# A change to a kernel

A Trainium2 kernel in raw Bass. Each change is traced through the code before it is run; then its result is given, and at the end why.

## The inputs

From the reference program:

~~~python
kernel_name = 'mk_macaron_d1_jaxref_r8_4f13b4'
~~~

The reference program's inputs, by name, type and shape:

~~~text
L0_attn_x: float32 [4, 1024, 128]
L0_attn_Wq: float32 [128, 128]
L0_attn_Wk: float32 [128, 128]
L0_attn_Wv: float32 [128, 128]
L0_attn_Wo: float32 [128, 128]
L0_attn_gamma: float32 [128]
L0_attn_beta: float32 [128]
L0_attn_Wg1: float32 [128, 8]
L0_attn_Wg2: float32 [8, 128]
L0_ffn_Wr: float32 [8, 128]
L0_ffn_br: float32 [8]
L0_ffn_W1: float32 [8, 512, 128]
L0_ffn_b1: float32 [8, 512]
L0_ffn_W2: float32 [8, 128, 512]
L0_ffn_b2: float32 [8, 128]
~~~

## The kernel

This version passes the check below. Parts that the changes do not touch are left out, as marked.

~~~python
from collections import namedtuple
from contextlib import ExitStack
import numpy as np
import concourse.bass as bass
from concourse import mybir
F32 = mybir.dt.float32
BF16 = mybir.dt.bfloat16
I32 = mybir.dt.int32
ALU = mybir.AluOpType
ACT = mybir.ActivationFunctionType
AX_X = mybir.AxisListType.X
P = 128
BATCH, SEQ, D = 4, 1024, 128
STEPS = SEQ // P
TOKEN_TILES = BATCH * STEPS
EXPERTS, FF = 8, 512
FB = FF // P
GROUPS = 2
GROUP_STEPS = STEPS // GROUPS
GROUP_TILES = TOKEN_TILES // GROUPS
SLOT_TILES = GROUP_TILES + EXPERTS - 1
# ... lines 22 to 25 left out
HEADS = 16
HD = D // HEADS
PAIRS = HEADS // 2
UH = HD * HD
# ... lines 30 to 36 stand in the diff
                      ("upper", P), ("ones", P), ("not_first", EXPERTS * GROUP_TILES),
                      ("prefer", EXPERTS), ("slot_tile", SLOT_TILES), ("token", TOKEN_TILES)):
    CONST[_name] = (_at, _width)
    _at += _width
# ... lines 41 to 46 left out
def step(k, it=0):
    return Step(2 * it + k, it + k // 2, k % 2)
def slot(k, it=0):
    return Slot(ROLL * it + k, ROLL // SLOT_BUFS * it + k // SLOT_BUFS, k % SLOT_BUFS, k % 2)
def wait(eng, sem, value):
    if isinstance(value, int) and value <= 0:
        return
    eng.wait_ge(sem, value)
def rolled(eng, body, first, loop_from, loop_to, end, by=2, edge=lambda: None):
    rounds = (loop_to - loop_from) // by
    for k in range(first, loop_from):
        body(k)
    with eng.Fori(0, rounds) as it:
        edge()
        for k in range(loop_from, loop_from + by):
            body(k, it)
    edge()
    for k in range(loop_from + rounds * by, end):
        body(k)
# ... lines 66 to 76 left out
        self.eng, self.sem, self.k = eng, sem, 0
# ... lines 78 to 81 left out
def build(nc, x, w1t, bias, w2t, wrt, br, wqkv, wg1t, wg2, wo, gamma, beta, decay, const, out):
    with ExitStack() as ctx:
        def sb(name, shape, dt=F32):
            return ctx.enter_context(nc.sbuf_tensor(name, shape, dt))
        def pb(name, shape=(P, 512)):
            return ctx.enter_context(nc.psum_tensor(name, list(shape), F32))
        def sem(name):
            return ctx.enter_context(nc.semaphore(name))
# ... lines 90 to 92 left out
        res = sb("res", [P, TOKEN_TILES * D])
# ... lines 94 to 106 left out
        gb_sb = sb("gb_sb", [P, 2])
        upper_bf = sb("upper_bf", [P, P], BF16)
        ones_bf = sb("ones_bf", [P, P], BF16)
        xn = [sb(f"xn{i}", [P, BATCH * D]) for i in range(2)]
        xnT = [sb(f"xnT{i}", [P, BATCH * P]) for i in range(2)]
        rn = [sb(f"rn{i}", [P, BATCH * D]) for i in range(2)]
        rnT = [sb(f"rnT{i}", [P, BATCH * P]) for i in range(2)]
        qkv = [sb(f"qkv{i}", [P, BATCH * 3 * D]) for i in range(2)]
# ... lines 115 to 119 left out
        kd = [sb(f"kd{i}", [P, BATCH * D]) for i in range(2)]
        qdT = [sb(f"qdT{i}", [P, BATCH * P]) for i in range(2)]
        qS = [sb(f"qS{i}", [P, 512]) for i in range(3)]
        o_in = sb("o_in", [P, BATCH * D])
        o_all = sb("o_all", [P, BATCH * D])
        o_n = sb("o_n", [P, BATCH * D])
        o_nT = sb("o_nT", [P, BATCH * P])
# ... lines 127 to 132 stand in the diff
        logits = sb("logits", [P, TOKEN_TILES * EXPERTS])
        onehot = sb("onehot", [P, GROUP_TILES * EXPERTS])
        onehot_bf = sb("onehot_bf", [P, GROUP_TILES * EXPERTS], BF16)
        total = sb("total", [P, GROUP_TILES * EXPERTS])
        upto = sb("upto", [P, GROUP_TILES * EXPERTS])
        place = sb("place", [P, GROUP_TILES * EXPERTS])
        pick = place
        best = sb("best", [P, GROUP_TILES])
# ... lines 141 to 151 left out
        AHEAD, OUTPUT, ROUTED = 0, BATCH, 2 * BATCH
        LN_W = max(3 * BATCH, GROUP_TILES)
        st = sb("st", [P, LN_W, 6])
        mean2, var, yy, tt, uu = (sb(n, [P, LN_W]) for n in ("mean2", "var", "yy", "tt", "uu"))
        rstd = [sb(f"rstd{i}", [P, LN_W]) for i in range(2)]
        shift = [sb(f"shift{i}", [P, LN_W]) for i in range(2)]
        bank = [pb(f"bank{i}") for i in range(8)]
        def cst(name, rows=P):
            a, w = CONST[name]
            return const_sb[0:rows, a:a + w]
        ident = cst("ident")
        per_batch = lambda ap, w=D: ap.rearrange("p (b d) -> p b d", b=BATCH)
        of_step = lambda t, s, w=BATCH * D: t[:, bass.ds(s.n * w, w)]
        x_loaded = [sem(f"x_loaded{c}") for c in range(STEPS)]
        const_loaded, decay_loaded = sem("const_loaded"), sem("decay_loaded")
        router_loaded, attn_w_loaded, expert_w_loaded = sem("router_loaded"), sem("attn_w_loaded"), sem("expert_w_loaded")
        zeroed, slots_cleared = sem("zeroed"), sem("slots_cleared")
        bf_ready, wg_ready, wg_copied = sem("bf_ready"), sem("wg_ready"), sem("wg_copied")
        token_ready, no_token, tokens_cleared = sem("token_ready"), sem("no_token"), sem("tokens_cleared")
        by_layer = lambda name: [sem(f"{name}{l}") for l in range(LAYERS)]
        by_unit = lambda name: [sem(f"{name}{u}") for u in range(UNITS)]
        rn_done, rnT_ready, rnT_copied, rows_kept = sem("rn_done"), sem("rnT_ready"), sem("rnT_copied"), sem("rows_kept")
        logits_ready, logits_added = sem("logits_ready"), sem("logits_added")
        logits_added0 = [sem(f"logits_added0_{g}") for g in range(GROUPS)]
        ln_chain0 = [sem(f"ln_chain0_{g}") for g in range(GROUPS)]
        route_chain, onehot_ready, counts_ready, counts_read, slots_known, owners_known = (
            by_unit("route_chain"), by_unit("onehot_ready"), by_unit("counts_ready"), by_unit("counts_read"),
            by_unit("slots_known"), by_unit("owners_known"))
        rows_sorted, tokens_sorted, tokens_loaded, fetched = (
            by_unit("rows_sorted"), by_unit("tokens_sorted"), by_unit("tokens_loaded"), by_unit("fetched"))
        slot_loaded = [[sem(f"slot_loaded{l}_{b}") for b in range(SLOT_BUFS)] for l in range(LAYERS)]
# ... lines 183 to 185 left out
        y_stored = [sem(f"y_stored{g}") for g in range(GROUPS)]
        res_stored, y_scattered = sem("res_stored"), sem("y_scattered")
        ln_chain, ln_ready, xn_done, xnT_ready, xnT_copied = (
            sem("ln_chain"), sem("ln_ready"), sem("xn_done"), sem("xnT_ready"), sem("xnT_copied"))
        qkv_ready, qkv_done, gate_ready, gate_done = sem("qkv_ready"), sem("qkv_done"), sem("gate_ready"), sem("gate_done")
        outer_done, kd_done, qT_ready, qdT_done = sem("outer_done"), sem("kd_done"), sem("qT_ready"), sem("qdT_done")
        state_ready, qS_done, o_in_done = sem("state_ready"), sem("qS_done"), sem("o_in_done")
        inter_ready, o_done, delta_ready, delta_masked, carry_done = (
            sem("inter_ready"), sem("o_done"), sem("delta_ready"), sem("delta_masked"), sem("carry_done"))
# ... lines 195 to 207 stand in the diff
            x_v = x.rearrange("(b c p) d -> p c b d", b=BATCH, p=P)
            out_v = out.rearrange("(b c p) d -> p c b d", b=BATCH, p=P)
            res_v = res[:, :].rearrange("p (c b d) -> p c b d", c=STEPS, b=BATCH)
            for c in range(STEPS):
# ... lines 212 to 221 left out
            def experts(l):
                def load(s, g):
                    wait(sp, slotT_ready[l], s.n - SLOT_BUFS + 1)
                    sp.dma_start(slot_x[s.buf], slots_in[g][bass.ds((s.n - g * SLOT_TILES) * P, P), :]).then_inc(slot_loaded[l][s.buf], 16)
                def store(t, g):
                    sp.wait_ge(b2_added[l], t + 1)
                    sp.dma_start(slots_out[g][bass.ds((t - g * SLOT_TILES) * P, P), :],
                                 slot_y[:, bass.ds(t * D, D)]).then_inc(y_stored[g], 16)
# ... lines 230 to 235 left out
                def load_tokens(g):
                    u = GROUPS * l + g
                    sp.wait_ge(tokens_sorted[u], 16 * GROUP_TILES)
# ... lines 239 to 241 left out
                sp.wait_ge(rows_sorted[GROUPS * l], 16 * GROUP_TILES)
                rolled(sp, move, -AHEAD_LOADS, SLOT_BUFS, SLOT_TILES - AHEAD_LOADS, SLOT_TILES - AHEAD_LOADS, by=ROLL)
                sp.wait_ge(rows_sorted[GROUPS * l + 1], 16 * GROUP_TILES)
# ... lines 245 to 249 left out
            for c in range(STEPS):
                sp.wait_ge(res_done, c + 1)
                sp.dma_start(out_v[:, c], res_v[:, c]).then_inc(res_stored, 16)
            sp.wait_ge(on_done, BATCH * STEPS)
            experts(1)
            sp.wait_ge(res_stored, 16 * STEPS)
            sp.wait_ge(y_scattered, 16 * LAYER_TILES)
        @block.gpsimd
# ... lines 258 to 263 stand in the diff
                if u < GROUPS:
                    pool.wait_ge(slots_cleared, 16 * GROUPS)
                for t in range(GROUP_TILES):
                    at = (u % GROUPS * GROUP_TILES + t) * D
                    pool.indirect_dma_start(
                        slots_in[u % GROUPS], bass.IndirectOffsetOnAxis(ap=slot_of[u][:, t:t + 1], axis=0),
# ... lines 270 to 278 left out
            def fetch(g, first, end):
                pool.wait_ge(y_stored[g], 16 * SLOT_TILES)
                for t in range(first, end):
                    at = (g * GROUP_TILES + t) * D
                    pool.indirect_dma_start(
                        res[:, at:at + D], None, slots_out[g],
                        bass.IndirectOffsetOnAxis(ap=slot_of[g][:, t:t + 1], axis=0),
                        compute_op=ALU.add).then_inc(fetched[g], 16)
            def scatter(g):
                pool.wait_ge(res_stored, 16 * STEPS)
                pool.wait_ge(tokens_loaded[GROUPS + g], 16)
                for t in range(g * SLOT_TILES, (g + 1) * SLOT_TILES):
                    pool.wait_ge(b2_added[1], t + 1)
                    pool.indirect_dma_start(
# ... lines 293 to 298 stand in the diff
                wait(pool, state_ready, PAIRS * (n - 1))
                for h in range(2):
                    for b in range(BATCH):
                        w = HEADS // 2
                        at = b * 3 * D + h * w * HD
                        k_ = qkv[par][:, at + D:at + D + w * HD].unsqueeze(2).to_broadcast([P, w * HD, HD])
                        v_ = (qkv[par][:, at + 2 * D:at + 2 * D + w * HD].rearrange("p (h e) -> p h e", e=HD)
                              .unsqueeze(2).to_broadcast([P, w, HD, HD]))
                        u_ = outer[par][:, b * UW + h * w * UH:b * UW + (h + 1) * w * UH]
                        last = pool.tensor_tensor(u_.rearrange("p (h d e) -> p h d e", d=HD, e=HD),
                                                  k_.rearrange("p (h d) e -> p h d e", d=HD), v_, ALU.mult)
                    last.then_inc(outer_done, 1)
            sort_rows(0)
            sort_rows(1)
            fetch(0, 0, GROUP_TILES)
            share = GROUP_TILES // 4
            for n in range(STEPS):
                if n == 0:
                    pool.wait_ge(y_stored[1], 16 * SLOT_TILES)
# ... lines 318 to 323 stand in the diff
            sort_tokens(3)
            for g in range(GROUPS):
                scatter(g)
        @block.scalar
        def _(act):
# ... lines 329 to 331 left out
            act.wait_ge(x_loaded[GROUP_STEPS - 1], 16)
            act.dma_start(w1_sb[:, :], w1t).then_inc(expert_w_loaded, 16)
            act.dma_start(biases[:, :], bias.partition_broadcast(P)).then_inc(expert_w_loaded, 16)
            act.dma_start(w2_sb[:, :], w2t).then_inc(expert_w_loaded, 16)
            for dst, src in ((wqkv_sb, wqkv), (wo_sb, wo), (wg1_sb, wg1t), (wg2_sb, wg2)):
                act.dma_start(dst[:, :], src).then_inc(attn_w_loaded, 16)
            act.dma_start(gb_sb[:, 0:1], gamma).then_inc(attn_w_loaded, 16)
            act.dma_start(gb_sb[:, 1:2], beta).then_inc(attn_w_loaded, 16)
            act.dma_start(decay_sb[:, :], decay).then_inc(decay_loaded, 16)
            def normalise(dst, src, par, col, done):
                for b in range(BATCH):
                    nc.scalar.activation(dst[:, b * D:(b + 1) * D], src(b), ACT.Identity,
                                         bias=shift[par][:, col + b:col + b + 1],
                                         scale=rstd[par][:, col + b:col + b + 1]).then_inc(done, 1)
            res_tile = lambda s: lambda b: res[:, bass.ds(s.n * BATCH * D + b * D, D)]
            def route_copy(r, par, src):
                act.wait_ge(rnT_ready, r + 1)
                wait(act, logits_ready, r - 1)
                nc.scalar.activation(rnT[par][:, :], src[:, :], ACT.Copy).then_inc(rnT_copied, 1)
            def expert_pass(l):
                def slotT_copy(t, par):
                    act.wait_ge(slotT_ready[l], t + 1)
                    wait(act, up_done[l], t - 1)
                    nc.scalar.activation(slotT[par], bank[par][:, 0:P], ACT.Copy).then_inc(slotT_copied[l], 1)
                def relu_copy(t, par):
                    act.wait_ge(hT_ready[l], t + 1)
                    wait(act, down_done[l], t - 1)
                    nc.scalar.activation(h_T[par][:, :], bank[4 + par][:, :], ACT.Relu).then_inc(hT_copied[l], 1)
# ... lines 360 to 364 left out
                rolled(act, copies, 0, 4, LAYER_TILES, LAYER_TILES + 2)
            def attn_front(s):
                act.wait_ge(xnT_ready, s.n + 1)
                wait(act, gate_ready, s.n - 1)
# ... lines 369 to 374 stand in the diff
                    nc.scalar.activation(qkv[s.par][:, b * 3 * D:(b + 1) * 3 * D], bank[3 + b % 2][:, 0:3 * D],
                                         ACT.Silu).then_inc(qkv_done, 1)
            def gate_tanh(s):
# ... lines 378 to 411 stand in the diff
                    at = slice((r * BATCH + b) * D, (r * BATCH + b + 1) * D)
                    last = nc.scalar.activation(normed[:, at], res[:, at], ACT.Identity, bias=shift[1][:, t:t + 1],
                                                scale=rstd[1][:, t:t + 1])
                last.then_inc(rows_kept, 1)
            for r in range(GROUP_STEPS):
                route_copy(r, r % 2, bank[r % 2])
            act.wait_ge(ln_chain0[1], SMALL + 2)
            act.wait_ge(rows_kept, GROUP_STEPS)
            normalise_step(GROUP_STEPS)
            for r in range(GROUP_STEPS, STEPS):
                if r + 1 < STEPS:
                    normalise_step(r + 1)
                route_copy(r, r % 2, bank[r % 2])
            act.wait_ge(wg_ready, 1)
# ... lines 426 to 432 stand in the diff
            def tile_stats(col, src, tiles=BATCH):
                for b in range(tiles):
                    last = nc.vector.bn_stats(st[:, col + b, :], src(b))
                return last
            def small(i, lo, hi, par, chain, base, ready):
                c = slice(lo, hi)
                stt = nc.vector.scalar_tensor_tensor
# ... lines 440 to 467 stand in the diff
                    r = g * GROUP_STEPS + c
                    dve.wait_ge(x_loaded[r], 16)
                    last = tile_stats(c * BATCH, lambda b: res[:, (r * BATCH + b) * D:(r * BATCH + b + 1) * D])
                last.then_inc(ln_chain0[g], 1)
                for i in range(SMALL + 1):
                    small(i, 0, GROUP_TILES, g, ln_chain0[g], 0, ln_chain0[g])
            def normalise_first_group():
                dve.wait_ge(ln_chain0[0], SMALL + 2)
                for t in range(GROUP_TILES):
                    ins = nc.vector.tensor_scalar(normed[:, t * D:(t + 1) * D], res[:, t * D:(t + 1) * D], rstd[0][:, t:t + 1],
                                                  shift[0][:, t:t + 1], ALU.mult, ALU.add)
                    if t % BATCH == BATCH - 1:
                        ins.then_inc(rows_kept, 1)
            def add_router_bias(at, src, tiles, added):
                n = tiles * EXPERTS
                nc.vector.tensor_tensor(
                    logits[:, bass.ds(at, n)].rearrange("p (b e) -> p b e", e=EXPERTS),
                    src[:, 0:n].rearrange("p (b e) -> p b e", e=EXPERTS),
                    br_sb[:, :].unsqueeze(1).to_broadcast([P, tiles, EXPERTS]), ALU.add).then_inc(added, 1)
# ... lines 487 to 541 left out
            def route(u):
                for part in (route_choose, route_read_counts, route_count, route_place, route_owners):
                    part(u)
            def expert_pass(l):
                experts = Experts(dve, owner_bias[l], (EXPERTS - 1) * BIAS_W)
                def add_b1(t, par, e):
                    dve.wait_ge(up_done[l], t + 1)
                    wait(dve, hT_ready[l], t - 1)
                    nc.vector.tensor_tensor(h_pre[par][:, :], bank[2 + par][:, :], biases[:, bass.ds(e, FF)],
                                            ALU.add).then_inc(b1_added[l], 1)
                def add_b2(t, par, e):
                    dve.wait_ge(down_done[l], t + 1)
                    nc.vector.scalar_tensor_tensor(out=slot_y[:, bass.ds(t * D, D)], in0=bank[6 + par][:, 0:D], scalar=0.5,
                                                   in1=biases[:, bass.ds(e + FF, D)], op0=ALU.mult,
                                                   op1=ALU.add).then_inc(b2_added[l], 1)
# ... lines 557 to 568 left out
                           COUNTS_AT + 3: route_place, COUNTS_AT + 4: route_owners}
                dve.wait_ge(owners_known[GROUPS * l], 1)
                rolled(dve, sums, 0, FIRST_ROLL, SLOT_TILES, SLOT_TILES - 3, by=ROLL, edge=experts.forget)
                dve.wait_ge(owners_known[GROUPS * l + 1], 1)
# ... lines 573 to 584 stand in the diff
                                        cst("decay_q").unsqueeze(1).to_broadcast([P, BATCH, P]),
                                        ALU.mult).then_inc(qdT_done, 1)
            def times_q(s, h):
                q_ = qkv[s.par][:, :].rearrange("p (b w) -> p b w", b=BATCH)
                wait(dve, o_in_done, PAIRS * s.n + h - 2)
                dve.wait_ge(state_ready, PAIRS * s.n + h + 1)
                q2 = q_[:, :, h * 2 * HD:(h + 1) * 2 * HD].unsqueeze(3).to_broadcast([P, BATCH, 2 * HD, HD])
                nc.vector.tensor_tensor(qS[h % 3][:, :].rearrange("p (b a e) -> p b a e", b=BATCH, e=HD),
                                        bank[h % 3][:, :].rearrange("p (b a e) -> p b a e", b=BATCH, e=HD),
                                        q2, ALU.mult).then_inc(qS_done, 1)
            def sum_d(s, h):
                dve.wait_ge(qS_done, PAIRS * s.n + h + 1)
                w = BATCH * 2 * HD
                nc.vector.tensor_reduce(o_in[:, h * w:(h + 1) * w].rearrange("p (a e) -> p a e", e=HD),
                                        qS[h % 3][:, :].rearrange("p (a d e) -> p a e d", d=HD, e=HD),
                                        AX_X, ALU.add).then_inc(o_in_done, 1)
            def join(s):
                dve.wait_ge(inter_ready, s.n + 1)
                dve.wait_ge(o_in_done, PAIRS * (s.n + 1))
                wait(dve, on_done, BATCH * s.n)
                w2 = 2 * HD
                nc.vector.tensor_tensor(
                    o_all[:, :].rearrange("p (b h w) -> p b h w", b=BATCH, w=w2),
                    bank[7][:, :].rearrange("p (b h w) -> p b h w", b=BATCH, w=w2),
# ... lines 609 to 621 stand in the diff
                wait(dve, wo_ready, s.n)
                nc.vector.scalar_tensor_tensor(out=o_gT[:, :], in0=gateT[s.par][:, :], scalar=1.0, in1=o_nT[:, :],
                                               op0=ALU.add, op1=ALU.mult).then_inc(gated, 1)
            def residual(s):
# ... lines 626 to 654 stand in the diff
                        small_steps(1)
                        if h + 1 < PAIRS:
                            times_q(here, h + 1)
                        small_steps(1)
# ... lines 659 to 680 stand in the diff
            normalise_first_group()
            route_stats(1)
            for g in range(GROUPS):
                dve.wait_ge(logits_ready, (g + 1) * GROUP_STEPS)
                add_router_bias(g * GROUP_TILES * EXPERTS, bank[4 + g], GROUP_TILES, logits_added0[g])
                route(g)
            dve.wait_ge(expert_w_loaded, 48)
            b2_ = biases[:, :].rearrange("p (e w) -> p e w", e=EXPERTS)[:, :, FF:BIAS_W]
            nc.vector.tensor_scalar(b2_, b2_, 0.5, None, ALU.mult).then_inc(b2_halved, 1)
# ... lines 690 to 703 stand in the diff
            mm = nc.tensor.matmul
            def transpose4(dst, src, done):
                for b in range(BATCH):
                    last = nc.tensor.transpose(dst[:, b * P:(b + 1) * P], src(b), ident)
                last.then_inc(done, 1)
            def route_product(r, par, dst, at):
                pe.wait_ge(rnT_copied, r + 1)
                for b in range(BATCH):
                    last = mm(dst[:, at + b * EXPERTS:at + (b + 1) * EXPERTS], rnT[par][:, b * P:(b + 1) * P], wr_sb[:, :],
                              start=True, stop=True)
                last.then_inc(logits_ready, 1)
            def route_counts(u):
                pe.wait_ge(onehot_ready[u], 1)
                n = GROUP_TILES * EXPERTS
                mm(counts(u)[:, 0:n], upper_bf[:, :], onehot_bf[:, :], start=True, stop=True)
                mm(counts(u)[:, n:2 * n], ones_bf[:, :], onehot_bf[:, :], start=True, stop=True).then_inc(counts_ready[u], 1)
            def expert_pass(l):
                experts = Experts(pe, owner[l], (EXPERTS - 1) * FF)
                def slot_transpose(s):
                    pe.wait_ge(slot_loaded[l][s.buf], 16 * (s.round + 1))
                    wait(pe, slotT_copied[l], s.n - 1)
                    nc.tensor.transpose(bank[s.par][:, 0:P], slot_x[s.buf], ident).then_inc(slotT_ready[l], 1)
                def up(s, e):
                    pe.wait_ge(slotT_copied[l], s.n + 1)
                    wait(pe, b1_added[l], s.n - 1)
                    mm(bank[2 + s.par][:, :], slotT[s.par], w1_sb[:, bass.ds(e, FF)],
                       start=True, stop=True).then_inc(up_done[l], 1)
                def h_transpose(s):
                    pe.wait_ge(b1_added[l], s.n + 1)
                    wait(pe, hT_copied[l], s.n - 1)
                    for f in range(FB):
                        last = nc.tensor.transpose(bank[4 + s.par][:, f * P:(f + 1) * P],
                                                   h_pre[s.par][:, f * P:(f + 1) * P], ident)
                    last.then_inc(hT_ready[l], 1)
                def down(s, e):
                    pe.wait_ge(hT_copied[l], s.n + 1)
                    wait(pe, b2_added[l], s.n - 1)
                    for f in range(FB):
                        last = mm(bank[6 + s.par][:, 0:D], h_T[s.par][:, f * P:(f + 1) * P],
                                  w2_sb[:, bass.ds(e + f * D, D)], start=(f == 0), stop=(f == FB - 1))
                    last.then_inc(down_done[l], 1)
                def stages(k, it=0):
# ... lines 746 to 755 left out
                    if l == 1 and k == COUNTS_AT + 1:
                        pe.wait_ge(counts_read[3], 1)
                    if 0 <= k - 2:
                        down(slot(k - 2, it), e_down)
                    if l == 1 and k == COUNTS_AT:
                        route_counts(3)
                pe.wait_ge(owners_known[GROUPS * l], 1)
                rolled(pe, stages, -1, FIRST_ROLL, SLOT_TILES, SLOT_TILES - 3, by=ROLL, edge=experts.forget)
                pe.wait_ge(owners_known[GROUPS * l + 1], 1)
                rolled(pe, stages, SLOT_TILES - 3, SLOT_TILES - 3, LAYER_TILES - 1, LAYER_TILES + 2, by=ROLL, edge=experts.forget)
# ... lines 766 to 780 stand in the diff
                wait(pe, delta_masked, s.n)
                mm(bank[6][:, :], wg_sb[:, :], xnT[s.par][:, :], start=True, stop=True).then_inc(gate_ready, 1)
            def state_product(s, h):
                pe.wait_ge(outer_done, 2 * s.n + 1 + h // (PAIRS // 2))
                before = PAIRS * s.n + h - 3 if h >= 3 else PAIRS * (s.n - 1) + 6 + h if h < 2 else PAIRS * (s.n - 1) + 5
                wait(pe, qS_done, before + 1)
                for a in range(2):
                    u = outer[s.par][:, :].rearrange("p (b w) -> p b w", b=BATCH)[:, :, (2 * h + a) * UH:(2 * h + a + 1) * UH]
                    to = bank[h % 3][:, :].rearrange("p (b a w) -> p b a w", b=BATCH, a=2)[:, :, a, :]
                    last = mm(to, decay_sb[:, (2 * h + a) * P:(2 * h + a + 1) * P], u, start=True, stop=True)
                last.then_inc(state_ready, 1)
            def inter_product(s):
                pe.wait_ge(qdT_done, s.n + 1)
                pe.wait_ge(carry_done, s.n + 1)
                wait(pe, res_done, s.n - 1)
                for b in range(BATCH):
                    last = mm(bank[7][:, b * D:(b + 1) * D], qdT[s.par][:, b * P:(b + 1) * P], carry[:, b * D:(b + 1) * D],
                              start=True, stop=True)
                last.then_inc(inter_ready, 1)
            def carry_product(s):
                pe.wait_ge(kd_done, s.n + 1)
                pe.wait_ge(gate_done, s.n + 1)
                for b in range(BATCH):
                    v_ = qkv[s.par][:, b * 3 * D + 2 * D:(b + 1) * 3 * D]
                    last = mm(bank[6][:, b * D:(b + 1) * D], kd[s.par][:, b * D:(b + 1) * D], v_, start=True, stop=True)
                last.then_inc(delta_ready, 1)
# ... lines 807 to 853 stand in the diff
                for k in range(GROUP_STEPS + 1):
                    r = g * GROUP_STEPS + k
                    if k < GROUP_STEPS:
                        pe.wait_ge(rows_kept, r + 1)
                        wait(pe, rnT_copied, r - 1)
                        transpose4(bank[r % 2], lambda b: normed[:, (r * BATCH + b) * D:(r * BATCH + b + 1) * D], rnT_ready)
                    if k >= 1:
                        route_product(r - 1, (r - 1) % 2, bank[4 + g], (k - 1) * BATCH * EXPERTS)
                if g == 0:
                    pe.wait_ge(bf_ready, 1)
                    route_counts(0)
            pe.wait_ge(counts_read[0], 1)
            route_counts(1)
            pe.wait_ge(counts_read[1], 1)
            pe.wait_ge(attn_w_loaded, 16 * 6)
            mm(bank[7][:, 0:D], wg1_sb[:, :], wg2_sb[:, :], start=True, stop=True).then_inc(wg_ready, 1)
            pe.wait_ge(expert_w_loaded, 48)
# ... lines 871 to 882 stand in the diff
    s = np.array([start * start ** i for i in range(HEADS)], dtype=np.float32)
    return (s * np.float32(1.0 + 1e-05)).astype(np.float64)
def constants():
    s, i = head_slopes(), np.arange(P, dtype=np.float64)
    diff = i[None, :] - i[:, None]
    decay = np.where(diff >= 0, np.exp(-s[:, None, None] * np.maximum(diff, 0)), 0.0)
    per_row = np.repeat(s, HD)
    head = np.arange(P) // HD
    parts = {
# ... lines 892 to 898 left out
        "not_first": np.tile((np.arange(EXPERTS * GROUP_TILES) % GROUP_TILES != 0)[None, :], (P, 1)),
        "prefer": np.tile((EXPERTS - np.arange(EXPERTS))[None, :], (P, 1)),
        "token": i[:, None] + P * (np.arange(STEPS)[:, None] + STEPS * np.arange(BATCH)[None, :]).reshape(1, -1),
        "slot_tile": np.tile(np.arange(SLOT_TILES)[None, :], (P, 1)),
# ... lines 903 to 934 left out
~~~

## The check

Each version is built for the chip and then run in the instruction-level simulator with its race detector on. The run must end, and the outputs must be finite and agree with the reference within bounds. A version can fail by a data race, a semaphore race, a deadlock, NaN or inf, wrong values, a read of memory that it has not written, or a refusal by the build. The simulator fills memory that was never written with NaN and refuses most reads of bytes that still belong to an earlier tile.

## Change 1, to the kernel above

~~~diff
--- before.py
+++ after.py
@@ -30,7 +30,8 @@
 UW = HEADS * UH
 EPS = 1e-5
 ROUND = 1.5 * 2.0 ** 23
-RSQRT_MAGIC = float(0x5F3759DF)
+RSQRT_MAGIC = float(0x5F3759DF + 0x00800000)
+ROOT_3_8 = float(np.sqrt(3 / 8))
 CONST = {}
 _at = 0
 for _name, _width in (("ident", P), ("carry_mask", P), ("decay_q", P), ("decay_k", P), ("decay_c", 1),
@@ -127,6 +128,7 @@
         o_gT = sb("o_gT", [P, BATCH * P])
         carry = sb("carry", [P, BATCH * D])
         carry_new = sb("carry_new", [P, BATCH * D])
+        carry_aged = sb("carry_aged", [P, BATCH * D])
         h_pre, h_T = kd, qdT
         slot_x = [o_all[:, i * D:(i + 1) * D] for i in range(SLOT_BUFS)]
         slotT = [o_n[:, i * D:(i + 1) * D] for i in range(2)]
@@ -195,13 +197,14 @@
         on_done, onT_ready, onT_copied, gated, wo_ready, res_done = (
             sem("on_done"), sem("onT_ready"), sem("onT_copied"), sem("gated"),
             sem("wo_ready"), sem("res_done"))
-        b2_halved = sem("b2_halved")
+        b2_halved, carry_aged_done = sem("b2_halved"), sem("carry_aged_done")
         counts = lambda u: bank[6] if u == 2 else bank[7]
         COUNTS_AT = 2
+        TURNS = range(-2, STEPS + 3)
+        ROUTE_TURN = GROUP_STEPS - 1 + 3
         FIRST_ROLL, SECOND_ROLL = 2 * SLOT_BUFS, SLOT_TILES - 3
         PASS_EDGES = (FIRST_ROLL, FIRST_ROLL + ROLL, SECOND_ROLL, SECOND_ROLL + ROLL, LAYER_TILES - (LAYER_TILES - 1 - SECOND_ROLL) % ROLL - 1)
-        NEWTON = 3
-        SMALL = 5 + 3 * NEWTON
+        SMALL = 11
         block = ctx.enter_context(nc.Block())
         @block.sync
         def _(sp):
@@ -258,6 +261,7 @@
         def _(pool):
             pool.memset(zeros, 0.0).then_inc(zeroed, 1)
             pool.memset(token_of[:, :], NO_TOKEN).then_inc(no_token, 1)
+            pool.memset(carry[:, :], 0.0).then_inc(carry_done, 1)
             def sort_rows(u):
                 pool.wait_ge(rows_kept, u * GROUP_STEPS + GROUP_STEPS)
                 pool.wait_ge(slots_known[u], 1)
@@ -293,6 +297,18 @@
                         out, bass.IndirectOffsetOnAxis(ap=token_of[:, t:t + 1], axis=0), slot_y[:, t * D:(t + 1) * D],
                         None, bounds_check=BATCH * SEQ - 1, oob_is_err=False,
                         compute_op=ALU.add).then_inc(y_scattered, 16)
+            def decay_keys(n):
+                pool.wait_ge(qkv_done, BATCH * (n + 1))
+                wait(pool, delta_ready, n - 1)
+                pool.tensor_tensor(per_batch(kd[n % 2][:, :]),
+                                   qkv[n % 2][:, :].rearrange("p (b w) -> p b w", b=BATCH)[:, :, D:2 * D],
+                                   cst("decay_k").unsqueeze(1).to_broadcast([P, BATCH, D]), ALU.mult).then_inc(kd_done, 1)
+            def update_carry(n):
+                pool.wait_ge(carry_done, n + 1)
+                pool.tensor_scalar(carry_aged[:, :], carry[:, :], cst("decay_c"), None, ALU.mult).then_inc(carry_aged_done, 1)
+                pool.wait_ge(carry_aged_done, n + 1)
+                pool.wait_ge(delta_masked, n + 1)
+                pool.tensor_tensor(carry[:, :], carry_aged[:, :], carry_new[:, :], ALU.add).then_inc(carry_done, 1)
             def outer_products(n):
                 par = n % 2
                 pool.wait_ge(qkv_done, BATCH * (n + 1))
@@ -318,6 +334,9 @@
                 if n < 4:
                     fetch(1, n * share, (n + 1) * share)
                 outer_products(n)
+                if n > 0:
+                    update_carry(n - 1)
+                decay_keys(n)
             sort_rows(2)
             sort_tokens(2)
             sort_rows(3)
@@ -369,6 +388,7 @@
                 nc.scalar.activation(xnT[s.par][:, :], bank[5][:, :], ACT.Copy).then_inc(xnT_copied, 1)
                 wait(act, qS_done, PAIRS * (s.n - 1))
                 wait(act, outer_done, 2 * (s.n - 1))
+                wait(act, kd_done, s.n - 1)
                 wait(act, delta_ready, s.n - 1)
                 for b in range(BATCH):
                     act.wait_ge(qkv_ready, BATCH * s.n + b + 1)
@@ -378,34 +398,33 @@
                 act.wait_ge(gate_ready, s.n + 1)
                 wait(act, gated, s.n - 1)
                 nc.scalar.activation(gateT[s.par][:, :], bank[6][:, :], ACT.Tanh, scale=0.5).then_inc(gate_done, 1)
-            def attention(k, it=0):
+            def attention(k):
+                here = step(k)
                 if 0 <= k + 1 < STEPS:
-                    attn_front(step(k + 1, it))
+                    attn_front(step(k + 1))
+                if 0 <= k - 3:
+                    route_copy(STEPS + k - 3, step(k - 3).par, bank[4])
                 if 0 <= k < STEPS:
-                    gate_tanh(step(k, it))
-                here = step(k, it)
-                act.wait_ge(ln_ready, here.n + 3)
-                if 1 <= k <= STEPS:
-                    s = step(k - 1, it)
-                    wait(act, onT_ready, s.n)
+                    gate_tanh(here)
+                if k - 2 < STEPS:
+                    act.wait_ge(ln_ready, k + 3)
+                if 0 <= k - 1 < STEPS:
+                    wait(act, onT_ready, k - 1)
                     normalise(o_n, lambda b: o_all[:, b * D:(b + 1) * D], here.par, OUTPUT, on_done)
                 if k + 2 < STEPS:
-                    s = step(k + 2, it)
-                    wait(act, xnT_ready, s.n - 1)
-                    normalise(xn[s.par], res_tile(s), here.par, AHEAD, xn_done)
-                if 1 <= k <= STEPS:
-                    s = step(k - 1, it)
-                    act.wait_ge(onT_ready, s.n + 1)
-                    wait(act, gated, s.n)
-                    nc.scalar.activation(o_nT[:, :], bank[5][:, :], ACT.Identity, bias=gb_sb[:, 1:2],
+                    wait(act, xnT_ready, k + 1)
+                    normalise(xn[here.par], res_tile(step(k + 2)), here.par, AHEAD, xn_done)
+                if 0 <= k - 1 < STEPS:
+                    act.wait_ge(onT_ready, k)
+                    wait(act, gated, k - 1)
+                    nc.scalar.activation(o_nT[:, :], bank[3][:, :], ACT.Identity, bias=gb_sb[:, 1:2],
                                          scale=gb_sb[:, 0:1]).then_inc(onT_copied, 1)
-                if k >= 2:
-                    s = step(k - 2, it)
+                if 0 <= k - 2 < STEPS:
+                    s = step(k - 2)
                     wait(act, rnT_ready, STEPS + s.n - 1)
                     normalise(rn[s.par], res_tile(s), here.par, ROUTED, rn_done)
                     act.wait_ge(rn_done, BATCH * (s.n + 1))
                     nc.scalar.activation(of_step(normed, s), rn[s.par][:, :], ACT.Copy).then_inc(rows_kept, 1)
-                    route_copy(STEPS + s.n, s.par, bank[3])
             def normalise_step(r):
                 for b in range(BATCH):
                     t = (r - GROUP_STEPS) * BATCH + b
@@ -426,7 +445,8 @@
             nc.scalar.activation(wg_sb[:, :], bank[7][:, 0:D], ACT.Copy).then_inc(wg_copied, 1)
             expert_pass(0)
             act.wait_ge(attn_w_loaded, 16 * 6)
-            rolled(act, attention, -2, 2, STEPS - 2, STEPS + 2)
+            for k in TURNS:
+                attention(k)
             expert_pass(1)
         @block.vector
         def _(dve):
@@ -440,28 +460,31 @@
                 dve.wait_ge(chain, base + i + 1)
                 if i == 0:
                     nc.vector.tensor_tensor(mean2[:, c], st[:, c, 1], st[:, c, 4], ALU.add)
-                    nc.vector.tensor_tensor(var[:, c], st[:, c, 2], st[:, c, 5], ALU.add)
+                    stt(out=var[:, c], in0=st[:, c, 2], scalar=D * EPS, in1=st[:, c, 5], op0=ALU.add, op1=ALU.add)
                     ins = nc.vector.tensor_tensor(tt[:, c], st[:, c, 1], st[:, c, 4], ALU.subtract)
                 elif i == 1:
                     ins = nc.vector.tensor_tensor(uu[:, c], tt[:, c], tt[:, c], ALU.mult)
                 elif i == 2:
-                    ins = stt(out=uu[:, c], in0=var[:, c], scalar=4.0 / D, in1=uu[:, c], op0=ALU.mult, op1=ALU.add)
+                    ins = stt(out=var[:, c], in0=var[:, c], scalar=4.0 / D, in1=uu[:, c], op0=ALU.mult, op1=ALU.add)
                 elif i == 3:
-                    ins = nc.vector.tensor_scalar(var[:, c], uu[:, c], 0.25, EPS, ALU.mult, ALU.add)
-                elif i == 4:
                     ins = nc.vector.tensor_scalar(yy[:, c].bitcast(I32), var[:, c].bitcast(I32), -0.5, RSQRT_MAGIC,
                                                   ALU.mult, ALU.add)
-                elif i == SMALL:
+                elif i in (4, 7):
+                    ins = nc.vector.tensor_tensor(tt[:, c], yy[:, c], yy[:, c], ALU.mult)
+                elif i == 5:
+                    ins = stt(out=uu[:, c], in0=tt[:, c], scalar=-0.5 / 4, in1=var[:, c], op0=ALU.mult, op1=ALU.mult)
+                elif i == 6:
+                    ins = stt(out=yy[:, c], in0=uu[:, c], scalar=1.5, in1=yy[:, c], op0=ALU.add, op1=ALU.mult)
+                elif i == 8:
+                    ins = stt(out=uu[:, c], in0=tt[:, c], scalar=ROOT_3_8 / 4, in1=var[:, c], op0=ALU.mult, op1=ALU.mult)
+                elif i == 9:
+                    ins = stt(out=tt[:, c], in0=uu[:, c], scalar=-10 / 8 / ROOT_3_8, in1=uu[:, c], op0=ALU.add, op1=ALU.mult)
+                elif i == 10:
+                    ins = stt(out=rstd[par][:, c], in0=tt[:, c], scalar=15 / 8, in1=yy[:, c], op0=ALU.add, op1=ALU.mult)
+                else:
                     stt(out=shift[par][:, c], in0=mean2[:, c], scalar=-0.5, in1=rstd[par][:, c],
                         op0=ALU.mult, op1=ALU.mult).then_inc(ready, 1)
                     return
-                elif (i - 5) % 3 == 0:
-                    ins = nc.vector.tensor_tensor(tt[:, c], yy[:, c], yy[:, c], ALU.mult)
-                elif (i - 5) % 3 == 1:
-                    ins = stt(out=uu[:, c], in0=tt[:, c], scalar=-0.5, in1=var[:, c], op0=ALU.mult, op1=ALU.mult)
-                else:
-                    dst = rstd[par] if i == SMALL - 1 else yy
-                    ins = stt(out=dst[:, c], in0=uu[:, c], scalar=1.5, in1=yy[:, c], op0=ALU.add, op1=ALU.mult)
                 ins.then_inc(chain, 1)
             def route_stats(g):
                 for c in range(GROUP_STEPS):
@@ -573,12 +596,6 @@
                 rolled(dve, sums, SLOT_TILES - 3, SLOT_TILES - 3, LAYER_TILES - 1, LAYER_TILES + 2, by=ROLL,
                        edge=experts.forget)
             def front(s):
-                dve.wait_ge(qkv_done, BATCH * (s.n + 1))
-                wait(dve, delta_ready, s.n - 1)
-                k_ = qkv[s.par][:, :].rearrange("p (b w) -> p b w", b=BATCH)[:, :, D:2 * D]
-                nc.vector.tensor_tensor(per_batch(kd[s.par][:, :]), k_,
-                                        cst("decay_k").unsqueeze(1).to_broadcast([P, BATCH, D]),
-                                        ALU.mult).then_inc(kd_done, 1)
                 dve.wait_ge(qT_ready, s.n + 1)
                 wait(dve, inter_ready, s.n - 1)
                 nc.vector.tensor_tensor(per_batch(qdT[s.par][:, :]), per_batch(bank[5][:, :]),
@@ -609,13 +626,10 @@
                     o_in[:, :].rearrange("p (h b w) -> p b h w", b=BATCH, w=w2), ALU.add).then_inc(o_done, 1)
             def mask_delta(s):
                 dve.wait_ge(delta_ready, s.n + 1)
+                dve.wait_ge(carry_done, s.n + 1)
                 nc.vector.tensor_tensor(per_batch(carry_new[:, :]), per_batch(bank[6][:, :]),
                                         cst("carry_mask").unsqueeze(1).to_broadcast([P, BATCH, D]),
                                         ALU.mult).then_inc(delta_masked, 1)
-            def update_carry(s):
-                dve.wait_ge(delta_masked, s.n + 1)
-                nc.vector.scalar_tensor_tensor(out=carry[:, :], in0=carry[:, :], scalar=cst("decay_c"), in1=carry_new[:, :],
-                                               op0=ALU.mult, op1=ALU.add).then_inc(carry_done, 1)
             def gate(s):
                 dve.wait_ge(onT_copied, s.n + 1)
                 dve.wait_ge(gate_done, s.n + 1)
@@ -626,29 +640,30 @@
                 dve.wait_ge(wo_ready, s.n + 1)
                 nc.vector.scalar_tensor_tensor(out=of_step(res, s), in0=bank[7][:, :], scalar=0.5, in1=of_step(res, s),
                                                op0=ALU.mult, op1=ALU.add).then_inc(res_done, 1)
-            def attention(k, it=0):
-                here = step(k, it)
-                base = (here.n + 2) * (SMALL + 1)
-                res_tile = lambda s: lambda b: res[:, bass.ds(s.n * BATCH * D + b * D, D)]
-                cols = []
-                if k >= 2:
-                    old = step(k - 2, it)
-                    dve.wait_ge(res_done, old.n + 1)
-                    last = tile_stats(ROUTED, res_tile(old))
-                    cols.append(ROUTED)
+            def attention(k):
+                here = step(k)
+                res_tile = lambda s: lambda b: res[:, (s * BATCH + b) * D:(s * BATCH + b + 1) * D]
+                cols, last = [], None
                 if k + 2 < STEPS:
-                    last = tile_stats(AHEAD, res_tile(step(k + 2, it)))
+                    last = tile_stats(AHEAD, res_tile(k + 2))
                     cols.append(AHEAD)
-                if 1 <= k <= STEPS:
-                    dve.wait_ge(o_done, here.n)
+                if 0 <= k - 1 < STEPS:
+                    dve.wait_ge(o_done, k)
                     last = tile_stats(OUTPUT, lambda b: o_all[:, b * D:(b + 1) * D])
                     cols.append(OUTPUT)
-                last.then_inc(ln_chain, 1)
-                todo = iter(range(SMALL + 1))
-                lo, hi = min(cols), max(cols) + BATCH
+                if 0 <= k - 2 < STEPS:
+                    residual(step(k - 2))
+                    dve.wait_ge(res_done, k - 1)
+                    last = tile_stats(ROUTED, res_tile(k - 2))
+                    cols.append(ROUTED)
+                todo = ()
+                if cols:
+                    last.then_inc(ln_chain, 1)
+                    todo = iter(range(SMALL + 1))
+                    lo, hi = min(cols), max(cols) + BATCH
                 def small_steps(count):
                     for _, i in zip(range(count), todo):
-                        small(i, lo, hi, here.par, ln_chain, base, ln_ready)
+                        small(i, lo, hi, here.par, ln_chain, (k + 2) * (SMALL + 1), ln_ready)
                 if 0 <= k < STEPS:
                     times_q(here, 0)
                     for h in range(PAIRS):
@@ -659,22 +674,19 @@
                         sum_d(here, h)
                 small_steps(SMALL + 1)
                 if 0 <= k + 1 < STEPS:
-                    front(step(k + 1, it))
+                    front(step(k + 1))
                 if 0 <= k < STEPS:
-                    mask_delta(here)
+                    if k + 1 < STEPS:
+                        mask_delta(here)
                     join(here)
-                    update_carry(here)
-                if 1 <= k <= STEPS:
-                    gate(step(k - 1, it))
-                    residual(step(k - 1, it))
-                if k >= 2:
-                    old = step(k - 2, it)
-                    dve.wait_ge(logits_ready, STEPS + old.n + 1)
-                    add_router_bias(old.n * (BATCH * EXPERTS), bank[4], BATCH, logits_added)
+                if 0 <= k - 1 < STEPS:
+                    gate(step(k - 1))
+                if 0 <= k - 3:
+                    dve.wait_ge(logits_ready, STEPS + k - 2)
+                    add_router_bias((k - 3) * BATCH * EXPERTS, bank[4], BATCH, logits_added)
             dve.wait_ge(const_loaded, 16)
             nc.vector.tensor_copy(upper_bf[:, :], cst("upper"))
             nc.vector.tensor_copy(ones_bf[:, :], cst("ones")).then_inc(bf_ready, 1)
-            nc.vector.memset(carry[:, :], 0.0).then_inc(carry_done, 1)
             dve.wait_ge(router_loaded, 32)
             nc.vector.tensor_copy(token[:, :], cst("token")).then_inc(token_ready, 1)
             route_stats(0)
@@ -690,14 +702,13 @@
             dve.wait_ge(b2_halved, 1)
             dve.wait_ge(slots_cleared, 16 * GROUPS)
             expert_pass(0)
-            dve.wait_ge(fetched[0], 16 * GROUP_TILES)
-            for k in range(-2, 2):
+            for k in TURNS:
+                if (k + 2) % GROUP_STEPS == 0 and k + 2 < STEPS:
+                    g = (k + 2) // GROUP_STEPS
+                    dve.wait_ge(fetched[g], 16 * GROUP_TILES)
                 attention(k)
-            dve.wait_ge(fetched[1], 16 * GROUP_TILES)
-            rolled(dve, attention, 2, 2, STEPS - 2, STEPS - 2)
-            route(2)
-            for k in range(STEPS - 2, STEPS + 2):
-                attention(k)
+                if k == ROUTE_TURN:
+                    route(2)
             expert_pass(1)
         @block.tensor
         def _(pe):
@@ -766,15 +777,14 @@
             def norm_transpose(s):
                 pe.wait_ge(xn_done, BATCH * (s.n + 1))
                 wait(pe, qdT_done, s.n)
-                wait(pe, onT_copied, s.n - 2)
                 transpose4(bank[5], lambda b: xn[s.par][:, b * D:(b + 1) * D], xnT_ready)
             def project(s, b):
                 pe.wait_ge(xnT_copied, s.n + 1)
                 wait(pe, qkv_done, BATCH * s.n + b - 1)
                 if b == 0:
-                    pe.wait_ge(rnT_copied, STEPS + s.n - 3)
+                    wait(pe, onT_copied, s.n - 2)
                 if b == 1:
-                    wait(pe, logits_added, s.n - 3)
+                    wait(pe, logits_added, s.n - 4)
                 mm(bank[3 + b % 2][:, 0:3 * D], xnT[s.par][:, b * P:(b + 1) * P], wqkv_sb[:, :],
                    start=True, stop=True).then_inc(qkv_ready, 1)
             def gate_product(s):
@@ -807,47 +817,48 @@
             def q_transpose(s):
                 pe.wait_ge(qkv_done, BATCH * (s.n + 1))
                 transpose4(bank[5], lambda b: qkv[s.par][:, b * 3 * D:b * 3 * D + D], qT_ready)
-            def out_transpose(s, k):
+            def out_transpose(s):
                 pe.wait_ge(on_done, BATCH * (s.n + 1))
-                pe.wait_ge(qdT_done, s.n + 3 if k + 1 < STEPS else STEPS)
-                transpose4(bank[5], lambda b: o_n[:, b * D:(b + 1) * D], onT_ready)
-            def out_product(s, k):
+                wait(pe, onT_copied, s.n)
+                transpose4(bank[3], lambda b: o_n[:, b * D:(b + 1) * D], onT_ready)
+            def out_product(s):
                 pe.wait_ge(gated, s.n + 1)
-                pe.wait_ge(o_done, s.n + 2 if k < STEPS else STEPS)
+                pe.wait_ge(o_done, min(s.n + 2, STEPS))
                 for b in range(BATCH):
                     last = mm(bank[7][:, b * D:(b + 1) * D], o_gT[:, b * P:(b + 1) * P], wo_sb[:, :], start=True, stop=True)
                 last.then_inc(wo_ready, 1)
             def route_transpose(s):
                 pe.wait_ge(rn_done, BATCH * (s.n + 1))
-                pe.wait_ge(rnT_copied, STEPS + s.n)
-                transpose4(bank[3], lambda b: rn[s.par][:, b * D:(b + 1) * D], rnT_ready)
-            def attention(k, it=0):
-                cur, nxt = step(k, it), step(k + 1, it)
+                wait(pe, logits_added, s.n)
+                transpose4(bank[4], lambda b: rn[s.par][:, b * D:(b + 1) * D], rnT_ready)
+            def attention(k):
+                cur, nxt = step(k), step(k + 1)
                 has_cur, has_nxt = 0 <= k < STEPS, 0 <= k + 1 < STEPS
-                if has_nxt:
-                    norm_transpose(nxt)
+                if 0 <= k - 2 < STEPS:
+                    out_product(step(k - 2))
                 for h in range(PAIRS):
                     if has_cur:
                         state_product(cur, h)
-                    if has_nxt and h < BATCH:
-                        project(nxt, h)
-                    if has_cur and h == BATCH:
+                    if has_nxt:
+                        if h == 0:
+                            norm_transpose(nxt)
+                        if 1 <= h <= BATCH:
+                            project(nxt, h - 1)
+                        if h == BATCH + 2:
+                            q_transpose(nxt)
+                    if has_cur and h == BATCH + 1:
                         gate_product(cur)
-                if has_nxt:
-                    q_transpose(nxt)
+                    if 0 <= k - 3 and h == BATCH + 2:
+                        route_transpose(step(k - 3))
                 if has_cur:
                     inter_product(cur)
-                    carry_product(cur)
-                if 1 <= k <= STEPS:
-                    out_transpose(step(k - 1, it), k)
-                if k >= 2:
-                    route_transpose(step(k - 2, it))
-                if 1 <= k <= STEPS:
-                    out_product(step(k - 1, it), k)
-                if k >= 2:
-                    old = step(k - 2, it)
-                    wait(pe, logits_added, old.n)
-                    route_product(STEPS + old.n, old.par, bank[4], 0)
+                    if k + 1 < STEPS:
+                        carry_product(cur)
+                if 0 <= k - 3:
+                    s = step(k - 3)
+                    route_product(STEPS + s.n, s.par, bank[4], 0)
+                if 0 <= k - 1 < STEPS:
+                    out_transpose(step(k - 1))
             pe.wait_ge(const_loaded, 16)
             pe.wait_ge(router_loaded, 32)
             for g in range(GROUPS):
@@ -871,12 +882,12 @@
             pe.wait_ge(wg_copied, 1)
             expert_pass(0)
             pe.wait_ge(decay_loaded, 16)
-            rolled(pe, attention, -1, 2, STEPS - 2, STEPS - 2)
-            pe.wait_ge(delta_masked, STEPS - 2)
-            route_counts(2)
-            pe.wait_ge(counts_read[2], 1)
-            for k in range(STEPS - 2, STEPS + 2):
+            for k in TURNS[1:]:
                 attention(k)
+                if k == ROUTE_TURN:
+                    pe.wait_ge(delta_masked, k + 1)
+                    route_counts(2)
+                    pe.wait_ge(counts_read[2], 1)
             expert_pass(1)
 def head_slopes():
     start = 2.0 ** (-2.0 ** (-(np.log2(HEADS) - 3)))
~~~

### Trace

1. The hunks, in order.
- Constants: `RSQRT_MAGIC` gains 0x00800000; `ROOT_3_8` is new.
- New SBUF tensor `carry_aged` [128, 512] fp32, 2 KiB per partition; new semaphore `carry_aged_done`.
- `TURNS` = -2..10, `ROUTE_TURN` = 6, `SMALL` = 11.
- GpSimd takes the `carry` memset, `decay_keys` (writes `kd`) and `update_carry` (writes `carry_aged`, `carry`), called in the step loop.
- ScalarE: `attn_front` waits on `kd_done`; `attention` is unrolled; `o_nT` reads bank 3; `route_copy` reads bank 4 at step k-3.
- VectorE: new `small` chain; `front` loses the `kd` write; `mask_delta` waits on `carry_done` and skips the last step; `residual` moves to turn k-2; the router bias moves to k-3; `route(2)` follows turn 6.
- TensorE: `out_transpose` goes to bank 3, `route_transpose` to bank 4; waits in `norm_transpose`, `project`, `out_transpose`, `route_transpose` change; the turn is reordered; `route_counts(2)` follows turn 6.

2. Arithmetic of `small`. `mean2` = m1+m2, `tt` = m1-m2, and after i=2 `var` = (4/D)(S1+S2+D·EPS) + (m1-m2)² = 4(v+EPS) = V. The plain magic gives y ≈ V^-0.5; one more exponent step doubles it, which is (v+EPS)^-0.5. Steps 4-6: u = -0.5·y²·V/4, y ← (1.5+u)y, a Newton step. Steps 7-10: with a = y²V/4, u = √(3/8)·a, `tt` = (u - (10/8)/√(3/8))·u = (3/8)a² - (10/8)a, `rstd` = (15/8 + that)·y, the third-order step. An error near 3.4% falls to about 0.2% and then to about 1e-8. The values hold. `ln_chain` gains 1 + 11 = 12 per turn, matching base `(k + 2) * (SMALL + 1)`; `cols` is non-empty for k = -2..9 and empty only at k = 10, where ScalarE also skips `ln_ready`.

3. `update_carry`. `carry_done` is 1 after the memset and n+2 after update n. Does the add overwrite `carry` under `inter_product(n)`? The add waits `delta_masked >= n+1`; `mask_delta(n)` waits `delta_ready >= n+1`, from `carry_product(n)`, which TensorE issues after `inter_product(n)`, and matmuls complete in program order. Does `mask_delta(n)` overwrite `carry_new` under the add of n-1? `dve.wait_ge(carry_done, s.n + 1)` is that add's increment. The two GpSimd instructions are joined by `carry_aged_done`. Updates run for n = 0..6, giving `carry_done` = 8, which is what `inter_product(7)` needs; `mask_delta` and `carry_product` also run for 0..6. All operands are SBUF.

4. `decay_keys`. It waits `qkv_done >= 4(n+1)` and `delta_ready >= n-1`, the reader of `kd[n % 2]` from step n-2. For n = 7 that is 6 of 7 reached. `kd` aliases `h_pre`. Before: `qkv_done` comes from TensorE work after `expert_pass(0)`, so the old readers are done. After: `decay_keys(7)` writes `kd[1]`, but `carry_product(7)` is now skipped, so nobody waits for `kd_done >= 8`; ScalarE's highest wait is 6 and TensorE's is 7. The next writer of `h_pre[1]` is `add_b1` in `expert_pass(1)`. Is it ordered? It waits `up_done[1]`, which needs `slot_loaded`, which SP issues after `sp.wait_ge(rows_sorted[GROUPS * l], 16 * GROUP_TILES)`. Those DMAs come from `sort_rows(2)`, issued on the GpSimd queue after `decay_keys(7)`. That is issue order only: no semaphore of `decay_keys(7)` lies on the path, and the Trainium skill, "GPSIMD Engine Reference", says completion of one Pool instruction does not hold back the next. This stays open as a possible race.

5. Bank 3. Writers in the attention: `project` b = 0, 2 and `out_transpose`. In turn k, `out_transpose(k-1)` follows `project(k+1, 2)`, whose reader is ScalarE's Silu. `on_done >= 4k` comes from `normalise` in ScalarE turn k, after `attn_front(k+1)` on a strict FIFO queue. `project(n, 0)` in turn n-1 overwrites the transpose of step n-3 and waits `onT_copied >= n-2`, its copy. For n = 7 that is 5, the copy of step 4. Closed.

6. Bank 4. Writers in turn k: `project(k+1, 1)`, `project(k+1, 3)`, `route_transpose(k-3)`, `route_product(k-3)`. `project(n, 1)` follows the product of step n-5 and waits `logits_added >= n-4`, correct. At h = 6, `q_transpose(nxt)` waits `qkv_done >= 4(k+2)` just before `route_transpose`, so the Silu read is over; for k = 7 to 10 the last projection was covered in turn 6. `route_product` waits `rnT_copied >= r+1`. `route_transpose(s)` waits `logits_added >= s`. This bank is ordered throughout.

7. Bank 5. `norm_transpose(n)` waits `qdT_done >= n`; `q_transpose` follows `qkv_done`, hence the `xnT` copy. The removed `onT_copied` wait guarded a use that has left this bank.

8. Bank 7. `out_product(k-2)` at the start of turn k waits `o_done >= k`, the join that read step k-1's product. `inter_product(k)` keeps `wait(pe, res_done, s.n - 1)`, now exactly `residual(k-2)`, the reader of that output. At k = 9 the wait is `o_done >= 8`. `route_counts(3)` comes after TensorE turn 10, whose `rn_done >= 32` follows `residual(7)`.

9. Bank 6. `route_counts(2)` waits `delta_masked >= 7`, which VectorE gives in turn 6 before `route(2)`; `gate_product(7)` follows `counts_read[2]`. `route(2)` needs logits of steps 0..3; step 3 is added in turn 6. Its wait on `logits_added` lies in lines left out.

10. Cycles, turn k. VectorE starts with `residual(k-2)`, needing `wo_ready >= k-1`; TensorE's first act supplies it from `gated` and `o_done` of VectorE turn k-1. `state_product(k, 0)` needs `outer_done`; GpSimd runs `outer_products(k)` after `decay_keys(k-1)` and `update_carry(k-2)`, which need only turn k-2 results. `update_carry(k-1)` needs `delta_masked >= k` from turn k-1. ScalarE `route_copy(k-3)` now stands before `gate_tanh(k)`; TensorE issues `route_transpose` at h = 6 needing only `qS_done`, `rn_done` of turn k-1 and `logits_added` of turn k-1. `carry_product` then waits `gate_done`, reachable. `ln_ready` completes within the h loop or just after it, before `front`. `norm_transpose(k+1)` needs `xn_done` from ScalarE turn k-1. `fetched[1]` is awaited at k = 2 and issued by n = 3 ahead of `outer_products(3)`; GpSimd reaches it after `update_carry(1)`, which needs VectorE turn 1, and `decay_keys(2)`. But `outer_products(2)` needs only `qkv_done >= 12` from turn 1, so no cycle forms.

11. End of the attention. `join(7)` reads `o_in`; `expert_pass(1)` aliases `o_all`, `o_n`, `qdT`. SP waits `on_done >= 32` before loading `slot_x`; `slotT_copy` follows the `onT_ready` wait on ScalarE. `qkv` rewrite waits `kd_done >= n-1`, the read of step n-2.

12. Weighing. Values, banks and counts close. The one open point is step 4: the GpSimd write of `kd[1]` at n = 7 lost its waiter when `carry_product(7)` was dropped, and the VectorE write of `h_pre[1]` is tied to it only through DMAs later in the GpSimd queue. No printed wait names `kd_done >= 8`. If the detector takes a DMA issue as not implying completion of the preceding compute instruction, it reports a write-after-write on `kd[1]`. The forecast is that data race.

Verdict before the run: it fails with a data race (chance of passing: 42 in 100).

### Result

The version failed with a data race.

~~~text
RaceCondition: Single-core race (core 0)
WRITE(kd1) without proper synchronization with prior op WRITE(kd1) which is Pool instruction #158, but this WRITE is only synchronized with Pool instructions through #157.
Prior Instruction I-938 :  PL TensorTensor wait:S[delta_ready]>=6 out=[dt.float32@kd1_set:[[512, 128], [1, 512]]] in=[dt.float32@qkv1_set+128:[[1536, 128], [384, 4], [1, 128]], dt.float32@const_sb_set+384:[[960, 128], [0, 4], [1, 128]]] op=AluOpType.mult  update:S[kd_done]++1
Current Instruction I-3908 : DVE TensorTensor out=[dt.float32@kd1_set:[[512, 128], [1, 512]]] in=[dt.float32@bank3_set:[[512, 128], [1, 512]], dt.float32@biases_set:R[DVE_tmp_3911][[5120, 128], [1, 512]]] op=AluOpType.add  update:S[b1_added1]++1
~~~

## Trying a fix

Step 4 found this fault. Pool instruction #158, the TensorTensor with `S[delta_ready]>=6`, is `decay_keys(7)` writing `kd1`; DVE's I-3908 is `add_b1`, ordered only through #157. Since `carry_product(7)` is skipped, that write serves nobody, so skipping it too is the repair.

~~~diff
--- before.py
+++ after.py
@@ -337,5 +337,6 @@
                 if n > 0:
                     update_carry(n - 1)
-                decay_keys(n)
+                if n + 1 < STEPS:
+                    decay_keys(n)
             sort_rows(2)
             sort_tokens(2)
~~~

The last Pool writes become `decay_keys(5)` on `kd[1]` and `decay_keys(6)` on `kd[0]`; TensorE awaits both in `carry_product` before `up` releases `add_b1`. `kd_done` ends at 7, the highest printed wait, so no wait starves. Pool's `update_carry(6)` is covered by `inter_product(7)`. The remaining risk is a second fault later in `expert_pass(1)` or `route(3)`, which rest partly on left-out lines; the banks and aliases recounted show none. Chance of passing: 86 in 100.

The patched version passed the check.

The pass confirms that dropping the last `decay_keys` closes the race and that no second fault showed in the later phases; the patched version was not run on a chip. The patch cures the fault and gives up only a product that nothing reads. Another place would be a TensorE wait for `kd_done` of 8 before `expert_pass(1)`, which would keep the dead write; no run tested it.

## Why change 1 failed

The rule comes from the message: a write must be synchronized with another engine's previous write to those bytes, which takes a semaphore path here because the two writes are on different engines. The Trainium skill, "GPSIMD Engine Reference", says that completion gates only a waiter on the instruction's semaphore and does not hold back the next Pool instruction.

In the passing kernel VectorE wrote `kd` in `front`, and `carry_product(7)` made TensorE wait ahead of `up`.

Several semaphore and DMA hops lie between the two writes, so actual harm on a chip is not settled (not run).

The trace in hindsight. Step 4 decided it: it found the alias, the dropped `carry_product(7)`, and highest waits of 6 and 7; step 12 ranked it first. The message settles step 12's doubt: the later Pool DMAs gave no ordering for that write.

Step 2's "about 1e-8" counts truncation only: the residual is (5/16)(2δ)³ with δ ≈ 0.00173, about 1.3e-8 in exact arithmetic, yet fp32 rounding near 6e-8 dominates; the conclusion holds.

Step 10 has three false details. Up to k = 8, VectorE turn k starts with the `tile_stats` of `AHEAD`, `OUTPUT` or both, not with `residual(k-2)`. `outer_products(2)` does not need only `qkv_done`: it also has `wait(pool, state_ready, PAIRS * (n - 1))`, which is 8. Up to k = 6, `route_transpose` also stands behind `q_transpose(k+1)`, which needs `qkv_done` of the same turn. ScalarE gives that in `attn_front(k+1)` ahead of `route_copy`, and `state_ready` = 8 comes from TensorE turn 0, so no cycle forms and the conclusion holds.

Step 9 rested on left-out lines for the `logits_added` wait in `route(2)`. The patched version passing in the simulator supports the conclusions of steps 2, 3 and 5 to 11; no second fault was named.

To carry over. When a change skips a consumer on the last trip, check whether its producer still runs on that trip and who now waits for its final semaphore value. If the buffer is aliased and the producer still runs, the next phase's writer on another engine must be ordered after its last write by a wait that shows that write complete, direct or carried through other engines, or by an explicit drain of the producer's engine and a wait on a later signal from it. The DMAs issued later on the GpSimd queue did not supply that order here.
